# A change to a kernel

A Trainium2 kernel in Tile. Each change is traced through the code before it is run; then its result is given, and at the end why.

## The inputs

From the reference program:

~~~python
kernel_name = 'mk_adj_resnorm_d2_adj_64_d89787'
def setup_inputs(seed: int = 0):
    np.random.seed(seed)
    _w = jnp.asarray
    def _rec_inputs():
        import jax
        import jax.numpy as jnp
        _gk = jax.random.key(seed)
        x = -0.0002928 + 1 * jax.random.normal(jax.random.fold_in(_gk, 1), (8, 2048, 64), jnp.float32)
        _a = jax.random.bernoulli(jax.random.fold_in(_gk, 2), 0.00195312, (2048, 2048))
        _a = jnp.logical_or(_a, jnp.swapaxes(_a, -1, -2))
        _a = jnp.logical_or(_a, jnp.eye(2048, dtype=bool))
        _af = _a.astype(jnp.float32)
        _af = _af / jnp.maximum(_af.sum(-1, keepdims=True), 1.0)
        adj = _af
        return x, adj
    x, adj = _rec_inputs()
    def _L0_gnn_setup():
        import jax, jax.numpy as jnp
        import numpy as np
        key = jax.random.key(seed)
        ks = jax.random.split(key, 5)
        B, N, IN, OUT, K, D = (32, 2048, 64, 64, 3, 16)
        x = jax.random.normal(ks[0], (B, N, IN), dtype=jnp.float32)
        A = jax.random.uniform(ks[1], (N, N), dtype=jnp.float32)
        A = A / jnp.sum(A, axis=-1, keepdims=True)
        embedding = jax.random.normal(ks[2], (N, D), dtype=jnp.float32) * 0.3
        weight = jax.random.normal(ks[3], (D, K, IN, OUT), dtype=jnp.float32) * 0.1
        bias = jax.random.normal(ks[4], (D, OUT), dtype=jnp.float32) * 0.1
        return {'x': x, 'A': A, 'embedding': embedding, 'weight': weight, 'bias': bias}
    _L0_gnn_all = _L0_gnn_setup()
    _L0_gnn_in = {k: v for k, v in _L0_gnn_all.items() if k in ('embedding', 'weight', 'bias', )}
    del _L0_gnn_all
    def _L1_gnn_setup():
        import jax, jax.numpy as jnp
        import numpy as np
        B, N, IN_SIZE, K, OUT = (32, 2048, 64, 2, 64)
        NUM_MATRICES = 2 * K + 1
        key = jax.random.key(seed)
        k1, k2, k3, k4 = jax.random.split(key, 4)
        inputs_and_state = jax.random.normal(k1, (B, N, IN_SIZE), dtype=jnp.float32)
        support0 = jax.random.uniform(k2, (N, N), dtype=jnp.float32) / N
        support1 = jax.random.uniform(k3, (N, N), dtype=jnp.float32) / N
        fan_in, fan_out = (IN_SIZE * NUM_MATRICES, OUT)
        std = 1.414 * np.sqrt(2.0 / (fan_in + fan_out))
        weight = jax.random.normal(k4, (fan_in, fan_out), dtype=jnp.float32) * std
        bias = jnp.zeros((OUT,), dtype=jnp.float32)
        return {'inputs_and_state': inputs_and_state, 'support0': support0, 'support1': support1, 'weight': weight, 'bias': bias}
    _L1_gnn_all = _L1_gnn_setup()
    _L1_gnn_in = {k: v for k, v in _L1_gnn_all.items() if k in ('weight', 'bias', )}
    del _L1_gnn_all
    return {
        "x": x,
        "adj": adj,
        "L0_gnn_embedding": _L0_gnn_in["embedding"],
        "L0_gnn_weight": _L0_gnn_in["weight"],
        "L0_gnn_bias": _L0_gnn_in["bias"],
        "L1_gnn_weight": _L1_gnn_in["weight"],
        "L1_gnn_bias": _L1_gnn_in["bias"],
    }
~~~

## The kernel

This version passes the check below. Parts that the changes do not touch are left out, as marked.

~~~python
from contextlib import ExitStack
import concourse.bass as bass
import concourse.tile as tile
from concourse import mybir
from concourse.masks import make_identity
from concourse._compat import with_exitstack
F32 = mybir.dt.float32
F32R = mybir.dt.float32r
BF16 = mybir.dt.bfloat16
I32 = mybir.dt.int32
AF = mybir.ActivationFunctionType
ALU = mybir.AluOpType
AX = mybir.AxisListType
PSUM = bass.MemoryType.PSUM
P = 128
B, N, C = 8, 2048, 64
NT = N // P
D = 16
DG = 4
EPS = 1e-5
FIRST = 8
HL = 8
RAW = 5
WARM = 8
SLOTS = 3
def rows(adj, t):
    h, j = divmod(t, NT // 2)
    return adj[h, :, :, j * P : (j + 1) * P].rearrange("k m n -> m k n")
@with_exitstack
def pattern(
# ... lines 31 to 33 left out
    xT: bass.AP,
    adj: bass.AP,
    diag: bass.AP,
    rcols: bass.AP,
# ... lines 38 to 42 left out
):
    nc = tc.nc
    def pool(stack, name, bufs, **kw):
        return stack.enter_context(tc.tile_pool(name=name, bufs=bufs, **kw))
# ... lines 47 to 49 left out
    rawp = pool(ctx, "fraw", RAW)
    spool = pool(ctx, "fs", 4)
    scratch = pool(ctx, "fdram", 1, space=bass.MemoryType.DRAM)
    psum = pool(ctx, "fps", 4, space=PSUM)
    hops = ctx.enter_context(ExitStack())
    rowpool = pool(ctx, "frow", 1, side="right")
    hpool = pool(ctx, "fhl", HL, side="right")
    z0pool = pool(hops, "fz0", 1, side="right")
    layer0 = ctx.enter_context(ExitStack())
    const = pool(layer0, "fconst", 1)
    work2 = pool(layer0, "fwork2", 2)
    def bank(name):
        return psum.tile([P, 2, 512], F32, tag="ps", name=name)
    z0 = [z0pool.tile([P, B * C], F32, tag=f"z0_{k}", name=f"z0_{k}") for k in range(NT)]
    z1 = keep.tile([P, NT, B * C], F32, tag="z1", name="z1")
    z2 = keep.tile([P, NT, B * C], F32, tag="z2", name="z2")
    z = [z0, [z1[:, t, :] for t in range(NT)], [z2[:, t, :] for t in range(NT)]]
    def bc(s, t):
        return z[s][t].rearrange("p (b c) -> p b c", c=C)
    rcol = keep.tile([P, NT], F32, tag="rcol", name="rcol")
    equal = keep.tile([P, 5 * NT], F32, tag="equal", name="equal")
    nonzero = keep.tile([P, 2 * NT], F32, tag="nonzero", name="nonzero")
    eps = keep.tile([P, 1], F32, tag="eps", name="eps")
    root = work.tile([P, B], F32, tag="ln_s", name="root")[:, :1]
    part = keep.tile([P, B], F32, tag="part", name="part")
    rrow = rowpool.tile([P, N], F32, tag="rrow", name="rrow")
    ident = keep.tile([P, P], F32, tag="ident", name="ident")
    pack_sb = const.tile([P, NT * D + C], F32, tag="pack", name="pack_sb")
    emb_sb = pack_sb[:, : NT * D].rearrange("p (t d) -> p t d", d=D)
    bias1 = pack_sb[:, NT * D :]
    ebias = const.tile([P, NT, C], F32, tag="ebias", name="ebias")
    w = [const.tile([P, D, C], F32, tag=f"w{k}", name=f"w{k}") for k in range(3)]
    v = keep.tile([P, 3, C], F32, tag="v", name="v")
    def load(q, to, src):
        return tc.keep_in_program_order(q.dma_start(out=to, in_=src))
    in_order = []
    def ordered(ins):
        if in_order:
            tc.keep_in_program_order(ins)
    def first_constants():
        load(nc.scalar, z[0][0][:, :BC], x[0, :, : B // 2].rearrange("n b c -> n (b c)"))
        load(nc.scalar, z[0][0][:, BC:], x[0, :, B // 2 :].rearrange("n b c -> n (b c)"))
        load(nc.scalar, z[0][NT // 2], x[NT // 2].rearrange("n b c -> n (b c)"))
        idle = spool.tile([P, P], BF16, tag="s", name="idle")
        tc.keep_in_program_order(nc.vector.memset(idle, 0.0))
        tc.keep_in_program_order(nc.vector.memset(eps, EPS))
        first = bank("first")
        tc.keep_in_program_order(nc.scalar.activation(root, eps, AF.Sqrt))
        for _ in range(WARM):
            nc.tensor.matmul(first[:, 0, :].rearrange("p (i n) -> p i n", n=P), lhsT=idle, rhs=idle.unsqueeze(1).to_broadcast([P, 4, P]), start=True, stop=True)
        nc.vector.memset(part, 1.0 / C)
        make_identity(nc, ident)
    def node_bias(pb):
        eT, b0_sb = bias_sb[:, : N // 4], bias_sb[:, N // 4 :]
        for j in range(4):
            for g in range(4):
                q = slice(32 * g, 32 * g + D)
                nc.tensor.matmul(
                    pb[g // 2][:, g % 2, j * C : (j + 1) * C], lhsT=eT[q, j * P : (j + 1) * P], rhs=b0_sb[q],
                    start=True, stop=True, tile_position=(32 * g, 0),
                )
    def keep_node_bias(pb, h):
        to = ebias[:, 8 * h : 8 * h + 8, :].rearrange("p (g t) c -> p g (t c)", g=2)
        ordered(nc.vector.tensor_copy(to, pb[h][:, :, : 4 * C]))
    wl = work2.tile([P, 5, C], F32, tag="t0", name="wl")
    bias_sb = work2.tile([P, N // 4 + C], F32, tag="t1", name="bias_sb")
# ... lines 116 to 118 left out
    def weights():
# ... lines 120 to 122 left out
        w24 = work2.tile([P, C], F32, tag="w24", name="w24")
        yield vec.tensor_add(w24, wl[:, 2, :], wl[:, 4, :])
        yield vec.tensor_sub(v[:, 0, :], wl[:, 0, :], w24)
        for h in range(2):
            q = slice(h * C, (h + 1) * C)
            yield vec.tensor_add(v[q, 0, :], v[q, 0, :], ident[q, q])
        yield vec.tensor_add(v[:, 1, :], wl[:, 1, :], wl[:, 3, :])
        yield vec.tensor_scalar_mul(v[:, 2, :], w24, 2.0)
        mean = work2.tile([P, 4], F32, tag="mean", name="mean")
# ... lines 132 to 136 left out
    def load_slab(src, shape):
        raw = rawp.tile(shape, F32, tag="raw", name="raw")
        load(nc.sync, raw, src)
        return raw
    def slab(k, n0, width):
        h, j = divmod(n0, N // 2)
        return load_slab(adj[h, k, :, j : j + width], [P, width])
    def places(raw):
        s = spool.tile(list(raw.shape), F32R, tag="s", name="s")
        ordered(nc.vector.tensor_scalar(s, raw, 0.0, None, ALU.not_equal))
        return s
    def places_equal(raw, n0, count):
        s = spool.tile(list(raw.shape), F32R, tag="s", name="s")
        r = rrow[:, n0 : n0 + raw.shape[1]]
        ordered(nc.vector.scalar_tensor_tensor(s, raw, 0.0, r, ALU.add, ALU.is_equal, accum_out=count))
        return s
    def high(src, to):
        ordered(nc.scalar.copy(to[0], src))
    def low(src, to):
        ordered(nc.vector.tensor_tensor(to[1], src, to[0], ALU.subtract))
    def halves(src, to=None):
        if to is None:
            to = [hpool.tile([P, B * C], F32R, tag="hl", name="hl") for _ in range(2)]
        high(src, to)
        low(src, to)
        return to
    def add_block(accs, s, hl, first, last):
        order = [(i, h) for i in range(len(accs)) for h in range(2)]
        if first:
            order.sort(key=lambda ih: (ih[0] // 4, ih[1]))
        for i, h in order:
            nc.tensor.matmul(
                accs[i], lhsT=s[:, i * P : (i + 1) * P], rhs=hl[h],
                start=(first and h == 0), stop=(last and h == 1),
            )
    todo = []
    def nothing():
        pass
    def run(steps, begun={}):
        got = [begun.get(i, {}) for i in range(len(steps))]
        for i in range(-6, len(steps)):
            for ahead in range(6, -1, -1):
                for lead, part in steps[i + ahead] if 0 <= i + ahead < len(steps) else ():
                    if lead == ahead:
                        part(got[i + ahead])
            for _ in range(2):
                if todo and i >= 0:
                    todo.pop(0)()
    def banks(n):
        pairs = [bank("acc") for _ in range(n // 2)]
        return [p[:, i] for p in pairs for i in range(2)]
    def evict(to, t, a, on_act):
        r = rcol[:, t : t + 1]
        if on_act:
            got = xcpool.tile(list(a.shape), F32, tag="ln_xc", name="got")
            ordered(nc.scalar.activation(got, a, AF.Copy, scale=r))
            ordered(nc.gpsimd.tensor_tensor(to, to, got, ALU.add))
        else:
            ordered(nc.vector.scalar_tensor_tensor(to, a, r, to, ALU.mult, ALU.add))
    def transpose(src, tag, pt=None):
        pt = bank("pt") if pt is None else pt
        for j in range(B // 2):
            for h in range(2):
                q = slice(h * C, (h + 1) * C)
                nc.tensor.transpose(pt[:, h, j * C : (j + 1) * C], src[q, 2 * j * C : 2 * (j + 1) * C], ident[q, q])
        tt = work2.tile([P, B // 2, P], F32, tag=tag, name=tag)
        ordered(nc.scalar.copy(
            tt.rearrange("p j (h n) -> p h j n", h=2), pt[:, :, : B // 2 * C].rearrange("p h (j n) -> p h j n", n=C)
        ))
        return tt
    def wide(c):
        return c.unsqueeze(2).to_broadcast([P, B, C])
    def rsqrt_parts(ss):
        def col(name):
            m = max(B, ss.shape[1])
            return (work if m == B else keep).tile(list(ss.shape), F32, tag=f"{name}{m}", name=name)
# ... lines 213 to 215 left out
        ordered(nc.scalar.activation(sd, ss, AF.Sqrt, bias=eps, scale=1.0 / C))
        yield None
        r0 = col("ln_r0")
        ordered(nc.vector.reciprocal(r0, sd))
# ... lines 220 to 225 left out
    def rsqrt(ss):
        return [*rsqrt_parts(ss)][-1]
    def squares(src):
        sq = work.tile(list(src.shape), F32, tag="ln_sq", name="sq")
        ordered(nc.scalar.activation(sq, src, AF.Square))
        return sq
    def square_sums(src, to):
        ordered(nc.vector.tensor_reduce(to, squares(src), AX.X, ALU.add))
    def layernorm(src):
        s = work.tile([P, B], F32, tag="ln_s", name="s")
        ordered(nc.vector.tensor_reduce(s, src, AX.X, ALU.add))
        ordered(nc.vector.tensor_tensor(s, s, part, ALU.mult))
        xc = xcpool.tile([P, B, C], F32, tag="ln_xc", name="xc")
# ... lines 239 to 242 left out
        ss = work.tile([P, B], F32, tag="ln_ss", name="ss")
# ... lines 244 to 249 left out
    def store(t, r):
        got = xcpool.tile([P, B, C], F32, tag="ln_xc", name="got")
        nc.gpsimd.tensor_tensor(got, bc(2, t), wide(r), ALU.mult)
        nc.scalar.dma_start(out=out[t], in_=got)
    def mix0(t, tt, at):
        acc = work.tile([P, B, C], F32, tag="acc", name="acc")
        for g in range(2):
            part = acc[:, 4 * g : 4 * g + 4, :]
            nc.gpsimd.tensor_tensor(
                part.rearrange("p (j i) c -> p j i c", j=2),
# ... lines 260 to 262 left out
            for dg in range(D // DG):
                for work_here in at.get((g, dg), ()):
                    work_here()
                ds = slice(dg * DG, (dg + 1) * DG)
                pm = bank("pm").rearrange("p j (i d c) -> p j i d c", i=2, d=DG)
                for i in range(2):
                    for k in range(3):
                        for j in range(2):
                            q = slice(j * C, (j + 1) * C)
                            nc.tensor.matmul(
                                pm[:, j, i], lhsT=tt[k][q, 2 * g + i, :], rhs=w[k][q, ds, :],
                                start=(k == 0), stop=(k == 2),
                            )
                for d in range(DG):
# ... lines 277 to 279 left out
                    ))
        return layernorm(acc)
    def project(t, hT, pus=None):
        for g in range(2):
            pm = bank("pu") if pus is None else pus[g]
            for i in range(2):
                for j in range(2):
                    q = slice(j * C, (j + 1) * C)
                    nc.tensor.matmul(
                        pm[:, j, i * 3 * C : (i + 1) * 3 * C], lhsT=hT[q, 2 * g + i, :], rhs=v[q],
# ... lines 290 to 295 left out
                ordered(nc.scalar.copy(to[k], got[:, :, :, 2 - k, :]))
            ordered(nc.vector.tensor_tensor(
                to[2], got[:, :, :, 0, :], bias1.unsqueeze(1).unsqueeze(1).to_broadcast([P, 2, 2, C]), ALU.add,
            ))
    HALF = N // 2
    Q = N // 4
    BC = B * C // 2
    KK = NT // 2
    first_constants()
    sums_of = scratch.tile([KK, 2, P, 4, Q], BF16, tag="sums", name="sums_of")
    S1, S2, S4, S3 = range(4)
    quarters = scratch.tile([KK, P, 2, 2, Q], BF16, tag="quarters", name="quarters")
    couple, stores = [], []
    def put_together(g, kk, x0, x1):
        to = z2[:, 2 * (kk % 8) : 2 * (kk % 8) + 2, :].rearrange("p t n -> p (t n)").bitcast(BF16)
        to = to.rearrange("p (i n) -> p i n", i=4)
        for i, (a, b, op) in enumerate((
            (x0[:, 1], x1[:, 1], ALU.add), (to[:, S1], x0[:, 0], ALU.subtract),
            (x1[:, 0], to[:, S2], ALU.subtract), (x0[:, 0], x0[:, 1], ALU.subtract),
        )):
            ordered(nc.vector.tensor_tensor(to[:, i], a, b, op))
        stores.append(lambda: ordered(nc.scalar.dma_start(out=sums_of[kk, g], in_=to)))
        if len(stores) > 1:
            stores.pop(0)()
    def hop_x(g, kk, j):
        k = kk + KK * j
        def features(got):
            if g == 0 and k == 0:
                got["raws"] = [
                    load_slab(adj[h, 0, :, n : n + m], [P, m]) for h, n, m in ((0, 0, P), (0, P, Q - P), (1, 0, Q))
                ]
        def operands(got):
            if g == 0 and k == 0:
                s = got["s"] = spool.tile([P, 2, Q], F32R, tag="s", name="s")
                hl = got["hl"] = [hpool.tile([P, B * C], F32R, tag="hl", name="hl") for _ in range(2)]
                parts = [s[:, 0, :P], s[:, 0, P:], s[:, 1]]
                halves_of = [(z[0][0][:, b : b + BC], [y[:, b : b + BC] for y in hl]) for b in (0, BC)]
                def places_of(i):
                    ordered(nc.vector.tensor_scalar(parts[i], got["raws"][i], 0.0, None, ALU.not_equal))
                places_of(0)
                for src, to in halves_of:
                    ordered(nc.vector.tensor_copy(to[0], src))
                places_of(1)
                low(*halves_of[0])
                low(*halves_of[1])
                places_of(2)
            else:
                if g == 0 and k == 1:
                    load(nc.sync, rcol, rcols)
                if g == 0 and k != KK:
                    load(nc.sync, z[0][k], x[k].rearrange("n b c -> n (b c)"))
                raw = load_slab(adj[:, k, :, g * Q : (g + 1) * Q].rearrange("h m n -> m h n"), [P, 2, Q])
                got["s"] = places(raw)
                got["hl"] = halves(z[0][k])
                if g == 1 and len(loads) > 6:
                    load(nc.sync, *loads.pop(0))
            couple.append(got["s"])
            if j == 1:
                put_together(g, kk, *couple)
                couple.clear()
        def out(i):
            t = 4 * g + i if i < 4 else 4 * g + i + 4
            a, r = accs[i], rcol[:, t : t + 1]
            if i % 2:
                ordered(nc.vector.tensor_scalar_mul(z[1][t], a, r))
            else:
                ordered(nc.scalar.activation(z[1][t], a, AF.Copy, scale=r))
        def use(got):
            s, hl = got["s"], got["hl"]
            if kk == 0 and j == 0:
                accs[:] = banks(8)
            last = kk == KK - 1 and j == 1
            add_block(accs, s.rearrange("p h n -> p (h n)"), hl, kk == 0 and j == 0, last)
            if last:
                for i in range(8 if g == 0 else 4):
                    out(i)
            seen = xcpool.tile([P, 2, Q], BF16, tag="ln_xc", name="seen")
            i = g * NT + k
            ordered(nc.scalar.activation(seen, s, AF.Copy, accum_out=nonzero[:, i : i + 1]))
            if j == 1:
                ordered(nc.scalar.dma_start(out=quarters[kk, :, :, g, :], in_=seen))
            if last and g == 1:
                stores.pop(0)()
                todo.extend(lambda i=i: out(i) for i in range(4, 8))
        return [(4, features), (2, operands), (0, use)]
    M1, M6, M7, M5, M3, M2, M4 = PRODUCTS = (
        ((0, 0), "B11", None), (S2, "T2", None), (S3, "T3", None), (S1, "T1", (1, 1)),
        (S4, "B22", (0, 1)), ((0, 1), "B21", (0, 0)), ((1, 1), "T4", (1, 0)),
    )
    def seven_products(s, to, sums, more, wait=4):
        kept = {}
        def sum_of_y(kk, name):
            def quarter(half, b):
                return z[s][kk + KK * (half - 1)][:, (b - 1) * BC : b * BC]
            def add(to, a, b, op):
                ordered(nc.vector.tensor_tensor(to, a, b, op))
                return to
            if name[0] == "B":
                return quarter(int(name[1]), int(name[2]))
            if name == "T2":
                if kk % 2 == 0:
                    tag = "acc" if kk < KK // 2 else "ln_sq"
                    kept[kk // 2] = work.tile([P, 2, BC], F32, tag=tag, name="t2")
                y = kept[kk // 2][:, kk % 2]
                return add(y, add(y, quarter(2, 2), quarter(1, 2), ALU.subtract), quarter(1, 1), ALU.add)
            if name == "T4":
                y = kept[kk // 2][:, kk % 2]
                return add(y, y, quarter(2, 1), ALU.subtract)
            y = xcpool.tile([P, BC], F32, tag="ln_xc", name="y")
            a, b = (quarter(1, 2), quarter(1, 1)) if name == "T1" else (quarter(2, 2), quarter(1, 2))
            return add(y, a, b, ALU.subtract)
        def step(p, kk):
            which, name, finished = PRODUCTS[p]
            def sum_y(got):
                got["y"] = sum_of_y(kk, name)
            def y_high(got):
                hl = hpool.tile([P, 2, BC], F32R, tag="hl", name="hl")
                got["hl"] = [hl[:, 0], hl[:, 1]]
                if name == "T4":
                    got["y"] = kept[kk // 2][:, kk % 2]
                elif name[0] == "B":
                    sum_y(got)
                high(got["y"], got["hl"])
            def y_low(got):
                low(got["y"], got["hl"])
            def load_sum(got):
                if which == (0, 0):
                    return
                raw = got["raw"] = rawp.tile([P, 2, Q], BF16, tag="raw", name="raw")
                if isinstance(which, tuple):
                    load(nc.sync, raw, quarters[kk, :, which[0]])
                else:
                    load(nc.sync, raw, sums_of[kk, :, :, which, :].rearrange("g m n -> m g n"))
            def operands(got):
                if which == (0, 0):
                    got["s"] = places(slab(kk, 0, HALF))
                else:
                    s = spool.tile([P, 2, Q], F32R, tag="s", name="s")
                    ordered(nc.scalar.copy(s, got["raw"]))
                    got["s"] = s.rearrange("p g n -> p (g n)")
                if loads:
                    load(nc.sync, *loads.pop(0))
            def use(got):
                if p == 0 and kk == 0:
                    sums.extend([bank("accT") for _ in range(2)] for _ in range(2))
                acc, hl, S = sums[p % 2], got["hl"], got["s"]
                for i in range(2):
                    for h in range(2):
                        for c in range(2):
                            nc.tensor.matmul(
                                acc[i][:, c], lhsT=hl[h][:, i * P : (i + 1) * P], rhs=S[:, c * 512 : (c + 1) * 512],
                                start=(kk == 0 and h == 0), stop=(kk == KK - 1 and h == 1),
                            )
                if p == 3:
                    sum_of_y(kk, "T4")
                for f in more.get((p, kk), ()):
                    f()
                if kk < KK - 1:
                    return
                if p < 6:
                    todo.extend([nothing] * wait)
                for i in range(2):
                    for c in range(2):
                        todo.append(lambda i=i, c=c: put(acc[i][:, c], i, c))
                while p == 6 and todo:
                    todo.pop(0)()
                todo.extend(more.get(p, ()))
            def put(src, i, c):
                src = src.rearrange("p (t n) -> p t n", n=P)
                def add(where, first, op=ALU.add):
                    ordered(nc.vector.tensor_tensor(to(*where, i, c), to(*first, i, c), src, op))
                product = PRODUCTS[p]
                if product is M1:
                    ordered(nc.scalar.copy(to(0, 0, i, c), src))
                elif product is M6:
                    add((0, 1), (0, 0))
                elif product is M7:
                    add((1, 0), (0, 1))
                elif product is M5:
                    add((1, 1), (1, 0))
                    add((0, 1), (0, 1))
# ... lines 477 to 479 left out
            return before + [(4, y_high), (3, y_low), (4, load_sum), (3 if p == 0 else 2, operands), (0, use)]
        return [step(p, kk) for p in range(7) for kk in range(KK)]
    def to_z2(a, b, i, c):
        return z2[:, 8 * a + 4 * c : 8 * a + 4 * c + 4, (2 * b + i) * P : (2 * b + i + 1) * P]
    def times_r(t):
        to = z2[:, t, :].rearrange("p (j n) -> p j n", n=P)
        r = rrow[:, t * P : (t + 1) * P].unsqueeze(1).to_broadcast([P, B // 2, P])
        nc.gpsimd.tensor_tensor(to, to, r, ALU.mult)
    accs = []
    in_order.append(True)
    pieces = weights()
    sums2 = []
    more = {
        (0, 3): [
            lambda: node_bias(sums2[1]),
            lambda: todo.extend(lambda h=h: keep_node_bias(sums2[1], h) for h in range(2)),
        ],
        1: [lambda: ordered(next(pieces)) for _ in range(13)],
        5: [lambda: times_r(0), lambda: times_r(1)],
    }
    second = seven_products(1, to_z2, sums2, more)
    run([hop_x(g, kk, j) for g in range(2) for kk in range(KK) for j in range(2)] + second)
    while todo:
        todo.pop(0)()
    in_order.clear()
    for _ in range(2):
        bank("skip")
    def operands(t):
        xt = work2.tile([P, B // 2, P], F32, tag="t0", name="xt")
        load(nc.sync, xt, xT[t])
        return [xt, transpose(z[1][t], "t1"), z[2][t].rearrange("p (j n) -> p j n", n=P)]
    zT, tpool = {}, ExitStack()
    last_h = {}
    sums3 = []
    def last_transposed():
        last_h["T"] = transpose(h, "hT", sums3[1][0])
    def last_projected():
        project(NT - 1, last_h["T"], (sums3[1][1], sums3[1][0]))
        layer0.close()
        t_pool = pool(tpool, "fzT", 1, reuse_waits="tile")
        for a in range(2):
            for c in range(2):
                zT[a, c] = t_pool.tile([P, 4, B * C], F32, tag=f"zT{a}{c}", name="zT")
    def to_zT(a, b, i, c):
        return zT[a, c][:, :, (2 * b + i) * P : (2 * b + i + 1) * P]
    def back(ts, pairs, b):
        to = [pairs[n // 4][:, :, n % 4 * P : (n % 4 + 1) * P] for n in range(len(ts))]
        for t, a in zip(ts, to):
            for i in range(2):
                block = slice((2 * b + i) * P, (2 * b + i + 1) * P)
                for j in range(2):
                    q = slice(j * C, (j + 1) * C)
                    nc.tensor.transpose(
                        a[:, j, i * C : (i + 1) * C], zT[t // 8, t // 4 % 2][q, t % 4, block], ident[q, q]
                    )
        return to
    def add_back(t, a, b):
        to = z[1][t][:, b * BC : (b + 1) * BC].rearrange("p (j n) -> p j n", j=2)
        ordered(nc.vector.scalar_tensor_tensor(to, a, rcol[:, t : t + 1], to, ALU.mult, ALU.add))
    def quarter_back(a, b, which):
        ts, got = range(8 * a, 8 * a + 8), []
        def two(n):
            for m in (n, n + 1):
                add_back(ts[m], got[m], b)
        work_here = [nothing, nothing, lambda: got.extend(back(ts, sums3[which], b)), nothing]
        return work_here + [lambda n=n: two(n) for n in range(0, 8, 2)]
    third = seven_products(0, to_zT, sums3, {
        (0, 5): [last_transposed],
# ... lines 548 to 551 left out
    def early(i):
        in_order.append(True)
        got = third_got[i] = {}
        for lead, part in sorted(third[i], key=lambda part: -part[0]):
            if lead > 0:
                part(got)
        third[i] = [part for part in third[i] if part[0] == 0]
        in_order.pop()
    tt, h = operands(0), None
    for t in range(NT):
        done = {}
        def between():
            if t > 0:
                done["hT"] = transpose(h, "hT")
            if t + 1 < NT:
                done["tt"] = operands(t + 1)
            if t + 2 < NT:
                times_r(t + 2)
        at = {(1, 3): [between]}
        if t == NT - 1:
            in_order.append(True)
            at = {(1, 0): [between], (1, 1): [lambda: project(t - 1, done["hT"])]}
        if t >= NT - 4:
            at[1, 2] = [lambda: early(t - NT + 4)]
        norm = mix0(t, tt, at)
        if t < NT - 1:
            in_order.append(True)
        h = next(norm)
        if t == NT - 1:
            todo.extend([nothing] * 2 + [lambda: next(norm)] * 3)
            break
        tt = done["tt"]
        if t > 0:
            project(t - 1, done["hT"])
        for _ in range(3):
            next(norm)
        in_order.clear()
    def count(name, src):
        c = work.tile([P, 1], F32, tag=name, name=name)
        tc.keep_in_program_order(nc.vector.tensor_reduce(c, src, AX.X, ALU.add))
        return c
    def check():
        zeros = work.tile([P, NT], F32, tag="zeros", name="zeros")
        tc.keep_in_program_order(nc.vector.tensor_scalar(zeros, rcol, 0.0, None, ALU.is_equal))
        bad = work.tile([P, 1], F32, tag="bad", name="bad")
        tc.keep_in_program_order(nc.vector.tensor_tensor(bad, count("n_nz", nonzero), count("n_eq", equal[:, : NT + 2 * (NT - G)]), ALU.not_equal))
        tc.keep_in_program_order(nc.vector.tensor_add(bad, bad, count("n_0", zeros)))
        ones = work.tile([P, 1], F32, tag="ones", name="ones")
        tc.keep_in_program_order(nc.vector.memset(ones, 1.0))
        return bad, ones
    def make_flag(bad, ones):
        pf = bank("pf")
        nc.tensor.matmul(pf[0:1, 0, 0:1], lhsT=bad, rhs=ones, start=True, stop=True)
        tc.keep_in_program_order(nc.vector.tensor_scalar(flag, pf[0:1, 0, 0:1], 0.0, None, ALU.is_gt))
    def load_flag():
        loaded, (odd,) = nc.values_load_multi_w_load_instructions(flag[0:1, 0:1], min_val=0, max_val=1)
        for load in loaded:
            behind.enter_context(tc.issue_after(load.ins))
        return odd
    G = 6
    late = []
    hls = {}
    sums = keep.tile([P, G, B], F32, tag="sums", name="sums")
    late_values = {}
    waiting = []
    def hop_g(k):
        def operands(got):
            if k == 0:
                hops.close()
            if k == 8:
                tpool.close()
            if k in (0, 8):
                side = dict(side="right") if k == 0 else {}
                late.append(pool(ctx, f"flate{k}", 1, reuse_waits="tile", **side))
            got["s"] = places_equal(slab(k, 0, G * P), 0, equal[:, k : k + 1])
            hl = late[-1].tile([P, 2, B * C], F32R, tag=f"hl{k}", name="hl")
            hls[k] = halves(z[1][k], [hl[:, 0], hl[:, 1]])
        def use(got):
            s, hl, end = got["s"], hls[k], k == NT - 1
            if k == 0:
                pairs = [*sums3[1], sums3[0][0]]
                accs[:] = [p[:, i] for p in pairs for i in range(2)]
            add_block(accs[:4], s, hl, k == 0, end)
            waiting.append((s[:, 4 * P :], hl, k == 0, end))
            if k > 0:
                while waiting:
                    add_block(accs[4:], *waiting.pop(0))
            if k in (1, 3):
                ts = range(8, 12) if k == 1 else range(12, NT)
                for t, a in zip(ts, back(ts, [sums3[0][1]], 0)):
                    add_back(t, a, 0)
            if end:
                for t, a in enumerate(accs):
                    evict(z[2][t], t, a, t % 2)
                bank("skip")
        return [(2, operands), (0, use)]
    def hop_tile(t, c):
        def operands(got):
            in_order.clear()
            raw = rawp.tile([P, 8, P], F32, tag="raw", name="raw")
            tc.keep_in_program_order(nc.sync.dma_start(out=raw, in_=rows(adj, t)[:, 8 * c : 8 * c + 8, :]))
            s = got["s"] = spool.tile([P, 8, P], F32R, tag="s", name="s")
            i = NT + 2 * (t - G) + c
            nc.vector.scalar_tensor_tensor(
                s, raw, 0.0, rrow[:, t * P : (t + 1) * P].unsqueeze(1).to_broadcast([P, 8, P]),
                ALU.add, ALU.is_equal, accum_out=equal[:, i : i + 1],
            )
        def last_half(pair, h):
            a, bs = pair[:, h, :BC], slice(4 * h, 4 * h + 4)
            evict(z[2][t][:, h * BC : (h + 1) * BC], t, a, False)
            ss = work.tile([P, B // 2], F32, tag="ln_ss", name="ss")
            src = bc(2, t)[:, bs]
            squared = work.tile(list(src.shape), F32, tag="ln_sq", name="sq")
            for b in range(B // 2):
                sq = squared[:, b]
                if b % 2:
                    nc.scalar.activation(sq, src[:, b], AF.Square, accum_out=ss[:, b : b + 1])
                else:
                    nc.vector.scalar_tensor_tensor(sq, src[:, b], 1.0, src[:, b], ALU.mult, ALU.mult, accum_out=ss[:, b : b + 1])
            scale = rsqrt(ss).unsqueeze(2).to_broadcast([P, B // 2, C])
            to = xcpool.tile([P, B // 2, C], F32, tag="ln_xc", name="got")
            nc.vector.tensor_tensor(to, src, scale, ALU.mult)
            nc.sync.dma_start(out=out[t][:, bs], in_=to)
        def last_tile(s):
            late_values[c] = s
            if c == 0:
                late_values["acc"] = bank("a")
            pair = late_values["acc"]
            for h, d in ((0, c),) if c == 0 else ((0, 1), (1, 0), (1, 1)):
                for i in range(8):
                    k = 8 * d + i
                    hl = [y[:, h * BC : (h + 1) * BC] for y in hls[k]]
                    add_block([pair[:, h, :BC]], late_values[d][:, i, :], hl, k == 0, k == NT - 1)
                if d == 1:
                    if h == 1:
                        late_values["odd"] = load_flag()
                    last_half(pair, h)
        def use(got):
            s = got["s"]
            if t == NT - 1:
                last_tile(s)
                if c == 0:
                    make_flag(*late_values["bad"])
                return
            if c == 0:
                late_values["acc"] = bank("a")[:, 0]
            a = late_values["acc"]
            for i in range(8):
                k = 8 * c + i
                add_block([a], s[:, i, :], hls[k], k == 0, k == NT - 1)
            if c == 0:
                return
            if t == NT - 2:
                late_values["bad"] = check()
            for o in (2 * (t - G), 2 * (t - G) + 1):
                if o < G:
                    square_sums(bc(2, o), sums[:, o, :])
            if t == 8:
                late_values["scales"] = rsqrt(sums.rearrange("p t b -> p (t b)"))
            if 10 <= t < 13:
                for o in (2 * t - 20, 2 * t - 19):
                    store(o, late_values["scales"][:, o * B : (o + 1) * B])
            evict(z[2][t], t, a, False)
            ss = work.tile([P, B], F32, tag="ln_ss", name="ss")
            square_sums(bc(2, t), ss)
            store(t, rsqrt(ss))
# ... lines 718 to 720 left out
    behind.close()
    return late_values["odd"]
@with_exitstack
def general(
    ctx: ExitStack,
    tc: tile.TileContext,
    x: bass.AP,
    adj: bass.AP,
    bias: bass.AP,
    pack: bass.AP,
    w0: bass.AP,
    out: bass.AP,
):
    nc = tc.nc
    const = ctx.enter_context(tc.tile_pool(name="const", bufs=1))
    zpool = ctx.enter_context(tc.tile_pool(name="z", bufs=1))
    work = ctx.enter_context(tc.tile_pool(name="work", bufs=2))
    apool = ctx.enter_context(tc.tile_pool(name="adj", bufs=SLOTS))
    ps_hop = ctx.enter_context(tc.tile_pool(name="ps_hop", bufs=2, space=PSUM))
    ps_tp = ctx.enter_context(tc.tile_pool(name="ps_tp", bufs=2, space=PSUM))
    ps_mix = ctx.enter_context(tc.tile_pool(name="ps_mix", bufs=2, space=PSUM))
    z = [zpool.tile([P, 2, B, C], F32, tag=f"z{t}", name=f"z{t}") for t in range(NT)]
    ident = const.tile([P, P], F32, tag="ident", name="ident")
    make_identity(nc, ident)
    emb_sb = const.tile([P, NT, D], F32, tag="emb", name="emb_sb")
    ebias = const.tile([P, NT, C], F32, tag="ebias", name="ebias")
    w = [const.tile([P, D, C], F32, tag=f"w{k}", name=f"w{k}") for k in range(3)]
    v = const.tile([P, 3, C], F32, tag="v", name="v")
    bias1 = const.tile([P, C], F32, tag="bias1", name="bias1")
    def load_constants():
        nc.scalar.dma_start(out=emb_sb, in_=pack[:, : NT * D].rearrange("p (t d) -> p t d", d=D))
        b0_sb = work.tile([D, C], F32, tag="ln_xc", name="b0_sb")
        nc.scalar.dma_start(out=b0_sb, in_=bias[0:D, N // 4 :])
        for g in range(4):
            eT = work.tile([D, N // 4], F32, tag="acc", name=f"eT{g}")
            nc.scalar.dma_start(out=eT, in_=bias[32 * g : 32 * g + D, : N // 4])
            pb = ps_tp.tile([P, 4, C], F32, tag="tp", name=f"pb{g}")
# ... lines 758 to 762 left out
        wl = work.tile([P, 5, C], F32, tag="ln_sq", name="wl")
# ... lines 764 to 766 left out
        w24 = work.tile([P, C], F32, tag="x2", name="w24")
        nc.vector.tensor_add(w24, wl[:, 2, :], wl[:, 4, :])
        nc.vector.tensor_sub(v[:, 0, :], wl[:, 0, :], w24)
        for h in range(2):
            q = slice(h * C, (h + 1) * C)
            nc.vector.tensor_add(v[q, 0, :], v[q, 0, :], ident[q, q])
        nc.vector.tensor_add(v[:, 1, :], wl[:, 1, :], wl[:, 3, :])
# ... lines 774 to 776 left out
    def load_block(t, tag):
        a = apool.tile([P, NT, P], F32, tag="a", name=f"a{t}_{tag}")
        nc.sync.dma_start(out=a, in_=rows(adj, t))
        blocks[t] = a
    def prefetch(o, i, tag):
        if i + SLOTS < NT:
            load_block(o[i + SLOTS], tag)
    def next_order(o):
        return o[NT - SLOTS :] + o[: NT - SLOTS]
    def hop(t, src, ks):
        ph = ps_hop.tile([P, B, C], F32, tag="hop", name="ph")
        for j, k in enumerate(ks):
            nc.tensor.matmul(ph, lhsT=blocks[t][:, k, :], rhs=src(k), start=(j == 0), stop=(j == NT - 1))
        return ph
    def first_sums(slabs):
        accs = [ps_hop.tile([P, B, C], F32, tag="hop", name="ph") for _ in range(2)]
        accs += [ps_tp.tile([P, B, C], F32, tag="tp", name="pt") for _ in range(2)]
        for _ in range(2):
            pm = ps_mix.tile([P, 2, B, C], F32, tag="mix", name="pm")
            accs += [pm[:, 0], pm[:, 1]]
        for k in range(NT):
            for t in range(FIRST):
                nc.tensor.matmul(
                    accs[t], lhsT=slabs[k][:, t, :], rhs=z[k][:, 0], start=(k == 0), stop=(k == NT - 1)
                )
        for t in range(FIRST):
            nc.scalar.copy(z[t][:, 1], accs[t])
    def transpose(src, tag):
        tt = work.tile([P, B // 2, P], F32, tag=tag, name=tag)
        pt = ps_tp.tile([P, B // 2, P], F32, tag="tp", name="pt")
        for j in range(B // 2):
            nc.tensor.transpose(pt[:, j, :], src[:, 2 * j : 2 * j + 2, :], ident)
        nc.scalar.copy(tt, pt)
        return tt
    def layernorm(src):
        def col(name):
            return work.tile([P, B], F32, tag=name, name=name)
        def wide(c):
            return c.unsqueeze(2).to_broadcast([P, B, C])
# ... lines 816 to 819 left out
        xc = work.tile([P, B, C], F32, tag="ln_xc", name="xc")
        nc.gpsimd.tensor_tensor(xc, src, wide(nm), ALU.add)
        sq = work.tile([P, B, C], F32, tag="ln_sq", name="sq")
# ... lines 823 to 839 left out
    def mix0(t, tt):
        acc = work.tile([P, B, C], F32, tag="acc", name="acc")
        for g in range(2):
            part = acc[:, 4 * g : 4 * g + 4, :]
            nc.gpsimd.tensor_tensor(
                part.rearrange("p (j i) c -> p j i c", j=2),
# ... lines 846 to 848 left out
            for dg in range(D // DG):
                ds = slice(dg * DG, (dg + 1) * DG)
                pm = ps_mix.tile([P, 2, 2, DG, C], F32, tag="mix", name="pm")
# ... lines 852 to 865 left out
    def project(t, h, u):
        hT = transpose(h, "hT")
        for g in range(2):
            pm = ps_mix.tile([P, 2, 512], F32, tag="mix", name="pu")
# ... lines 870 to 885 left out
    with tc.tile_pool(name="slab", bufs=1) as spool:
        slabs = []
        for k in range(NT):
            nc.scalar.dma_start(out=z[k][:, 0], in_=x[k])
            slabs.append(spool.tile([P, FIRST, P], F32, tag=f"s{k}", name=f"s{k}"))
# ... lines 891 to 895 left out
    upool = ctx.enter_context(tc.tile_pool(name="u", bufs=1))
    u = [upool.tile([P, 2, B, C], F32, tag=f"u{t}", name=f"u{t}") for t in range(NT)]
# ... lines 898 to 906 left out
    for i, t in enumerate(order):
# ... lines 908 to 911 left out
        x2 = work.tile([P, B, C], F32, tag="x2", name="x2")
# ... lines 913 to 931 left out
    for i, t in enumerate(order):
        ph = hop(t, lambda k: z[k][:, 1], ks)
        acc = work.tile([P, B, C], F32, tag="acc", name="acc")
# ... lines 935 to 937 left out
def gnn_kernel(tc, x, xT, adj, diag, rcols, bias, pack, w0, out):
    nc = tc.nc
    with tc.tile_pool(name="flag", bufs=1) as fpool:
        flag = fpool.tile([1, 1], I32, tag="flag", name="flag")
        odd = pattern(tc, x, xT, adj, diag, rcols, bias, pack, w0, out, flag)
        with tc.If(odd > 0):
            general(tc, x, adj, bias, pack, w0, out)
def kernel(x, adj, L0_gnn_embedding, L0_gnn_weight, L0_gnn_bias, L1_gnn_weight, L1_gnn_bias):
# ... lines 946 to 948 left out
    def lay(a):
        return _np.ascontiguousarray(a)
    def spread(a):
        to = _np.zeros((4, 32, a.shape[2]), a.dtype)
        to[:, :D] = a.transpose(1, 0, 2)
        return to.reshape(P, -1)
    def twice(a):
        return _np.concatenate([a, a], axis=0)
    x, adj, emb = _np.asarray(x), _np.asarray(adj), _np.asarray(L0_gnn_embedding)
# ... lines 958 to 977 left out
    args = [nc.dram_tensor(k, a.shape, mybir.dt.from_np(a.dtype), kind="ExternalInput").ap() for k, a in arrays.items()]
    args.append(nc.dram_tensor("out_0", (NT, P, B, C), F32, kind="ExternalOutput").ap())
# ... lines 980 to 982 left out
    got = r.results[0]["out_0"]
    return lay(got.transpose(2, 0, 1, 3).reshape(B, N, C))
~~~

## The check

Each version is built for the chip and then run in the instruction-level simulator with its race detector on. The run must end, and the outputs must be finite and agree with the reference within bounds. A version can fail by a data race, a semaphore race, a deadlock, NaN or inf, wrong values, a read of memory that it has not written, or a refusal by the build. The simulator fills memory that was never written with NaN and refuses most reads of bytes that still belong to an earlier tile. Tile gives a tile its slot at its first write; tiles of one tag take their slots in the order in which the code first writes them, while other ready work may be reordered; a deadlock over slots is found when the kernel is built. The race detector takes semaphore waits and drains, with what follows from them, as order. Queue order serves between TensorE's matmuls and transposes, except in the row-tile case below; on another engine it does not order a compute instruction's write after an earlier compute instruction's read, whatever the distance. It also counts as data races, when nothing orders them, two engines on one PSUM bank and 32-partition quadrant, reads included; two matmuls from different row tiles of one tiling mode into one bank and quadrant; and two Pool instructions in which different Q7 cores both read or both write the same 16 partitions, the cores being counted from each operand's start partition. A wait on an engine's compute instruction covers its earlier compute instructions. Most reads of SBUF or PSUM bytes last written under another tensor's name are refused, padding included.

## Change 1, to the kernel above

~~~diff
--- before.py
+++ after.py
@@ -88,7 +88,6 @@
             tc.keep_in_program_order(ins)
     def first_constants():
         load(nc.scalar, z[0][0][:, :BC], x[0, :, : B // 2].rearrange("n b c -> n (b c)"))
-        load(nc.scalar, z[0][0][:, BC:], x[0, :, B // 2 :].rearrange("n b c -> n (b c)"))
         load(nc.scalar, z[0][NT // 2], x[NT // 2].rearrange("n b c -> n (b c)"))
         idle = spool.tile([P, P], BF16, tag="s", name="idle")
         tc.keep_in_program_order(nc.vector.memset(idle, 0.0))
@@ -160,9 +159,9 @@
         high(src, to)
         low(src, to)
         return to
-    def add_block(accs, s, hl, first, last):
+    def add_block(accs, s, hl, first, last, halves_first=False):
         order = [(i, h) for i in range(len(accs)) for h in range(2)]
-        if first:
+        if first or halves_first:
             order.sort(key=lambda ih: (ih[0] // 4, ih[1]))
         for i, h in order:
             nc.tensor.matmul(
@@ -305,7 +304,7 @@
     sums_of = scratch.tile([KK, 2, P, 4, Q], BF16, tag="sums", name="sums_of")
     S1, S2, S4, S3 = range(4)
     quarters = scratch.tile([KK, P, 2, 2, Q], BF16, tag="quarters", name="quarters")
-    couple, stores = [], []
+    couple, stores, due = [], [], []
     def put_together(g, kk, x0, x1):
         to = z2[:, 2 * (kk % 8) : 2 * (kk % 8) + 2, :].rearrange("p t n -> p (t n)").bitcast(BF16)
         to = to.rearrange("p (i n) -> p i n", i=4)
@@ -313,17 +312,15 @@
             (x0[:, 1], x1[:, 1], ALU.add), (to[:, S1], x0[:, 0], ALU.subtract),
             (x1[:, 0], to[:, S2], ALU.subtract), (x0[:, 0], x0[:, 1], ALU.subtract),
         )):
-            ordered(nc.vector.tensor_tensor(to[:, i], a, b, op))
+            due.append(lambda to=to[:, i], a=a, b=b, op=op: ordered(nc.vector.tensor_tensor(to, a, b, op)))
         stores.append(lambda: ordered(nc.scalar.dma_start(out=sums_of[kk, g], in_=to)))
-        if len(stores) > 1:
-            stores.pop(0)()
     def hop_x(g, kk, j):
         k = kk + KK * j
         def features(got):
             if g == 0 and k == 0:
-                got["raws"] = [
-                    load_slab(adj[h, 0, :, n : n + m], [P, m]) for h, n, m in ((0, 0, P), (0, P, Q - P), (1, 0, Q))
-                ]
+                got["raws"] = [load_slab(adj[0, 0, :, :P], [P, P])]
+                load(nc.sync, z[0][0][:, BC:], x[0, :, B // 2 :].rearrange("n b c -> n (b c)"))
+                got["raws"] += [load_slab(adj[h, 0, :, n:Q], [P, Q - n]) for h, n in ((0, P), (1, 0))]
         def operands(got):
             if g == 0 and k == 0:
                 s = got["s"] = spool.tile([P, 2, Q], F32R, tag="s", name="s")
@@ -339,20 +336,36 @@
                 low(*halves_of[0])
                 low(*halves_of[1])
                 places_of(2)
+            elif g == 0 and k == KK:
+                s = got["s"] = spool.tile([P, 2, Q], F32R, tag="s", name="s")
+                raws = [load_slab(adj[h, k, :, :Q], [P, Q]) for h in range(2)]
+                hl = got["hl"] = [hpool.tile([P, B * C], F32R, tag="hl", name="hl") for _ in range(2)]
+                high(z[0][k], hl)
+                for h in range(2):
+                    ordered(nc.vector.tensor_scalar(s[:, h], raws[h], 0.0, None, ALU.not_equal))
+                    if h == 0:
+                        low(z[0][k], hl)
             else:
                 if g == 0 and k == 1:
                     load(nc.sync, rcol, rcols)
-                if g == 0 and k != KK:
+                if g == 0:
                     load(nc.sync, z[0][k], x[k].rearrange("n b c -> n (b c)"))
                 raw = load_slab(adj[:, k, :, g * Q : (g + 1) * Q].rearrange("h m n -> m h n"), [P, 2, Q])
                 got["s"] = places(raw)
                 got["hl"] = halves(z[0][k])
                 if g == 1 and len(loads) > 6:
                     load(nc.sync, *loads.pop(0))
+            for _ in range(2):
+                if due:
+                    due.pop(0)()
             couple.append(got["s"])
             if j == 1:
+                if len(stores) > 1:
+                    stores.pop(0)()
                 put_together(g, kk, *couple)
                 couple.clear()
+                while g == 1 and kk >= KK - 2 and due:
+                    due.pop(0)()
         def out(i):
             t = 4 * g + i if i < 4 else 4 * g + i + 4
             a, r = accs[i], rcol[:, t : t + 1]
@@ -365,7 +378,7 @@
             if kk == 0 and j == 0:
                 accs[:] = banks(8)
             last = kk == KK - 1 and j == 1
-            add_block(accs, s.rearrange("p h n -> p (h n)"), hl, kk == 0 and j == 0, last)
+            add_block(accs, s.rearrange("p h n -> p (h n)"), hl, kk == 0 and j == 0, last, g == 0 and k == KK)
             if last:
                 for i in range(8 if g == 0 else 4):
                     out(i)
@@ -375,7 +388,8 @@
             if j == 1:
                 ordered(nc.scalar.dma_start(out=quarters[kk, :, :, g, :], in_=seen))
             if last and g == 1:
-                stores.pop(0)()
+                while stores:
+                    stores.pop(0)()
                 todo.extend(lambda i=i: out(i) for i in range(4, 8))
         return [(4, features), (2, operands), (0, use)]
     M1, M6, M7, M5, M3, M2, M4 = PRODUCTS = (
@@ -656,8 +670,8 @@
                 s, raw, 0.0, rrow[:, t * P : (t + 1) * P].unsqueeze(1).to_broadcast([P, 8, P]),
                 ALU.add, ALU.is_equal, accum_out=equal[:, i : i + 1],
             )
-        def last_half(pair, h):
-            a, bs = pair[:, h, :BC], slice(4 * h, 4 * h + 4)
+        def last_half(a, h):
+            bs = slice(4 * h, 4 * h + 4)
             evict(z[2][t][:, h * BC : (h + 1) * BC], t, a, False)
             ss = work.tile([P, B // 2], F32, tag="ln_ss", name="ss")
             src = bc(2, t)[:, bs]
@@ -676,16 +690,18 @@
             late_values[c] = s
             if c == 0:
                 late_values["acc"] = bank("a")
-            pair = late_values["acc"]
             for h, d in ((0, c),) if c == 0 else ((0, 1), (1, 0), (1, 1)):
+                if h == 1 and d == 0:
+                    late_values["acc"] = bank("a")
+                a = late_values["acc"][:, 0, :BC]
                 for i in range(8):
                     k = 8 * d + i
                     hl = [y[:, h * BC : (h + 1) * BC] for y in hls[k]]
-                    add_block([pair[:, h, :BC]], late_values[d][:, i, :], hl, k == 0, k == NT - 1)
+                    add_block([a], late_values[d][:, i, :], hl, k == 0, k == NT - 1)
                 if d == 1:
                     if h == 1:
                         late_values["odd"] = load_flag()
-                    last_half(pair, h)
+                    last_half(a, h)
         def use(got):
             s = got["s"]
             if t == NT - 1:
~~~

### Trace

1. The diff in order.
 - `first_constants`: drops the scalar-queue load of `z[0][0][:, BC:]`.
 - `add_block`: new `halves_first`, which only sorts the matmul order.
 - `put_together`: the four DVE operations into `z2` go into a list `due`; the store pop leaves.
 - `features`: three raw tiles (tag `raw`, 5 slots), with the dropped load now on the sync queue.
 - `operands`: a branch for k == KK with two raw tiles; two `due` pops per call; store pop at j == 1; a drain for g == 1, kk >= 6.
 - `use`: passes the flag, and stores are drained by `while`.
 - `last_half`/`last_tile`: the second half takes its own PSUM tile (tag `ps`, 4 slots).

2. Who writes `z[0][0][:, BC:]` before its first read? Steps run from i = -6; `features` has lead 4, so step 0 emits it at i = -4. The reader is `nc.vector.tensor_copy(to[0], src)` in step 0's `operands`, lead 2, at i = -2. The writer comes first in program order under the same tile, so the dependency is recorded. BC is assigned before the run. Slab widths: P = 128, then n:Q with n = 128 gives 384, then 512. They match `parts` `s[:, 0, :P]`, `s[:, 0, P:]`, `s[:, 1]`.

3. Raw slots. Step 0 takes three at i = -4. Step 1 is kk 0, j 1, hence k = 8 = KK, and takes two at i = -1. That is five tiles in five slots. The sixth (step 2, i = 0) needs the first, read at i = -2. Every wait points backwards in program order.

4. The KK branch. `z[0][8]` is still loaded in `first_constants`, so the removed test `k != KK` loses nothing: for g == 0 the else branch never sees k = 0 or 8. `high` writes hl[0] on ScalarE before `low` reads it. `s[:, 0]` and `s[:, 1]` are both written, [P, 512] each, from raws of the same shape. The `hl` tiles are first written in order hl[0], hl[1]. These are the operand kinds step 0 uses: fp32 in SBUF to F32R in SBUF on DVE, legal for the engine. For g == 1, KK goes through the else branch and rereads `z[0][8]`, still live.

5. Do the lambdas bind the right objects? `lambda to=to[:, i], a=a, b=b, op=op` evaluates its defaults at append time. The store lambda closes over the locals `kk`, `g`, `to` of one `put_together` call. No late binding across calls.

6. Does a store go out before its four writes?
 - kk 0, j 1: due has 4, stores has 1.
 - kk 1, j 0 pops two, j 1 pops two: due is empty; one store, not more than 1, so none goes; then stores has 2 and due 4.
 - kk 2, j 1: due emptied again, then store kk 0 goes.
 A middle trip repeats this, so a store follows its writes by a whole couple. The chained operations (`to[:, S1]`, then `to[:, S2]`) keep their order in the FIFO list, and Tile sees those read-after-write pairs.

7. Does g = 1 overwrite a `z2` area before its store? Area kk % 8 is next written from couple (1, kk), eight couples later, while stores lag two. Store (0, kk) is traced first, so the writes get a wait on it.

8. Are the `s` tiles still live when the deferred reads are traced? There are 4 slots of tag `s`. Couple kk holds tiles 2kk and 2kk+1; its operations are traced after the writes of tiles 2kk+2 and 2kk+3. Tile 2kk+4, which needs slot 2kk, is first written in the next `operands`. The initial `idle` shifts slot numbers, but reuse distance stays four. Matmul readers: operands(n) is traced at i = n-2 and use(n-4) at i = n-4, also earlier. No reuse waits on a later instruction.

9. The tail is different, since product 0 uses lead 3. At i = 29 step 32's `operands` runs before step 31's, so first writes go 28, 29, 30, 32, 31, 33.
 - 32 needs 27 (couple 13, g 1 kk 5): its four operations pop in operands 28 and 29, at i = 26 and 27, and use(27) is at i = 27.
 - 31 needs 28 (couple g 1 kk 6): the drain `kk >= KK - 2` runs those at i = 27; use(28) is at i = 28.
 - 33 at i = 30 needs 29, used at i = 29.
 - Couple kk 7 is drained inside operands 31.
 Without the drain, kk 6 would finish in operands 31, after the write of 31 that needs tile 28. The drain line removes exactly that cycle.

10. Last stores. At operands 31 store kk 5 goes; kk 6 and kk 7 remain. `while stores: stores.pop(0)()` in use(31) sends both. The first `load_sum` of `sums_of` is product 1, step 40, lead 4, at i = 36. `put` for M1 writes `z2` only after product 0's last step. Both follow in trace order. Parts of `step` and `seven_products` are left out; the printed leads settle this.

11. Matmul order. With `halves_first`, step 1 goes hl[0] into accumulators 0..3, then hl[1], then 4..7. `start` needs `first`, False here, and `stop` needs `last`, False. Each accumulator has its own bank already opened by step 0, so only the order of the matmuls across the accumulators changes. The PSUM page of the Trainium skill says a matmul without `first_mm` adds where the bit is set, as it is there.

12. The last tile. c = 0 takes bank A and accumulates h 0, d 0 into `A[:, 0, :256]`; `make_flag` takes pf. At c = 1, (0, 1) still reads `late_values["acc"]` as A and stops at k = 15; `last_half(a, 0)` evicts A. Then h 1, d 0 takes B, with start at k = 0, and d 1 continues in B. Does B find a slot? Written tiles around it are the accumulators of t = 13, t = 14, then A, pf, B; B reuses the slot of t = 13, evicted much earlier. The slot total stays four.

13. Could the DVE eviction of A meet a matmul in its bank? B is another slot, hence other banks, and A gets no more matmuls. `a` has 256 columns, matching `z[2][t][:, h * BC : (h + 1) * BC]`. `late_values[d]` has both s tiles alive among four slots. The old name `pair` no longer appears in either function.

14. SBUF space: no new pool or larger tag; the `raw` and `s` maxima are unchanged.

15. Weighing. Nothing found fails. The riskiest new accesses are the deferred DVE reads of `s` tiles near the reordered tail; `while g == 1 and kk >= KK - 2 and due:` closes that, and the two-couple lag of `stores` closes the DRAM side. The forecast is that the version passes, with remaining doubt in left-out lines.

Verdict before the run: it passes the check (chance of passing: 90 in 100).

### Result

The version passed the check.

## Why change 1 passed

A near version deadlocked:

~~~text
DeadlockException: Deadlock detected!
Tile s_1061 (needed by I-1062, InstTensorScalarPtr from kernel.py::145) is waiting for a slot of tag 's' (without tag= or offset=, a tile's tag is its name) of pool 'fs' (bufs=4); all of that tag's slots are held by s_1025, s_1056, s_965, s_993.
Tile raw_1195 (needed by I-1196, InstDMACopy from kernel.py::84) is waiting for a slot of tag 'raw' (without tag= or offset=, a tile's tag is its name) of pool 'fraw' (bufs=5); all of that tag's slots are held by raw_1059, raw_1096, raw_1122, raw_1157, raw_1179.
[cut]
~~~

From that version to this one:

~~~diff
--- before.py
+++ after.py
@@ -365,5 +365,5 @@
                 put_together(g, kk, *couple)
                 couple.clear()
-                while g == 1 and kk == KK - 1 and due:
+                while g == 1 and kk >= KK - 2 and due:
                     due.pop(0)()
         def out(i):
~~~

The weak point is the tail of the first hop, where `due` postpones the four DVE reads that `put_together` used to trace at once. Each `operands` call writes its `s` tile first and pops two operations afterwards. In a steady stretch a couple therefore finishes one trip before its slot is asked for again.

Product 0 breaks that rhythm: its `operands` has lead 3 against 2 for the hops. At i = 29 step 32 writes its tile before step 31 does. Counting steps, `fs` with four slots then holds 28, 29, 30 and 32 when 31 needs one.

`while g == 1 and kk >= KK - 2 and due:` runs all four operations of couple kk 6 (tiles 28 and 29) at i = 27, so 28 is free after its use at i = 28.

With `kk == KK - 1` only two of them are popped in step 30. The fourth, `(x0[:, 0], x0[:, 1], ALU.subtract)`, reads tile 28 and is traced after the write of 31. The third, `(x1[:, 0], to[:, S2], ALU.subtract)`, reads tile 29 and is traced there too, and 30 and 32 are read later still, so no slot is free. The message fits: `s_1061` waits in an `InstTensorScalarPtr` while four tiles hold `fs`. It names no step; that `s_1061` is 31 and the holders are 28, 29, 30 and 32 is likely. The wait on `raw_1195` is likely a consequence.

The rule, slots given in code order of first writes, is the check's; the counts come from the code.

On a chip. No chip run of this version is shown, and a pass in the simulator leaves that open.

The trace in hindsight. The forecast was right. Step 9 decided it: it found the swapped first writes "28, 29, 30, 32, 31, 33" and predicted the cycle that arises without the wider drain, which the near version then showed. Step 8 holds for the steady stretch and step 9 rightly treats the tail apart. Step 10 noted that parts of `step` and `seven_products` are left out, but its i = 36 follows from printed leads. The pass settles, in the simulator, the remaining doubt in step 15 about left-out lines.

To carry over. When reads of slot tiles are deferred through a list popped by later steps, recount the slot reuse where the next stage has another lead and its first writes overtake the last ones of the old stage. There, when the write and the deferred reads are kept in program order on one engine, as `ordered` does on DVE here, the reads must be traced before the write that needs their slot.
